# Front-phase rebalancing: early low-half split moved to GpSimd, per-pair mirror assignment, PE warm-up matmuls moved and lengthened

A Trainium2 kernel in raw Bass, reviewed for correctness before it was run.

## The reference

~~~python
import numpy as np
import jax
import jax.numpy as jnp
def _softmax(x, axis=-1):
    return jax.nn.softmax(x, axis=axis)
def _gelu(x):
    return jax.nn.gelu(x, approximate=True)
def _silu(x):
    return jax.nn.silu(x)
def _sigmoid(x):
    return jax.nn.sigmoid(x)
def _layernorm(x, axis=-1, eps=1e-05):
    m = jnp.mean(x, axis=axis, keepdims=True)
    v = jnp.var(x, axis=axis, keepdims=True)
    return (x - m) / jnp.sqrt(v + eps)
def _scatter_add(tgt, idx, src, axis=0):
    return tgt.at[idx].add(src)
def _segment_sum(src, seg, n):
    return jax.ops.segment_sum(src, seg, n)
kernel_name = 'mk_adj_preln_d1_adj_r2_3937d6'
def setup_inputs(seed: int=0):
    np.random.seed(seed)
    _w = jnp.asarray
    def _rec_inputs():
        import jax
        import jax.numpy as jnp
        _gk = jax.random.key(seed)
        x = 7.22e-05 + 1 * jax.random.normal(jax.random.fold_in(_gk, 1), (8, 2048, 128), jnp.float32)
        _a = jax.random.bernoulli(jax.random.fold_in(_gk, 2), 0.000976562, (2048, 2048))
        _a = jnp.logical_or(_a, jnp.swapaxes(_a, -1, -2))
        _a = jnp.logical_or(_a, jnp.eye(2048, dtype=bool))
        _af = _a.astype(jnp.float32)
        _af = _af * jax.random.uniform(jax.random.fold_in(_gk, 3), (2048, 2048), jnp.float32, 0.05, 0.119748)
        adj = _af
        return (x, adj)
    x, adj = _rec_inputs()
    def _L0_gnn_setup():
        import jax, jax.numpy as jnp
        import numpy as np
        B, N, F_IN, F_OUT = (8, 2048, 128, 128)
        key = jax.random.key(seed)
        k1, k2, k3 = jax.random.split(key, 3)
        H = jax.random.normal(k1, (B, N, F_IN), dtype=jnp.float32)
        W = jax.random.normal(k2, (F_IN, F_OUT), dtype=jnp.float32) * (1.0 / np.sqrt(F_IN))
        A = jax.random.normal(k3, (N, N), dtype=jnp.float32) * (1.414 * np.sqrt(2.0 / (N + N)))
        return {'H': H, 'W': W, 'A': A}
    _L0_gnn_all = _L0_gnn_setup()
    _L0_gnn_in = {k: v for k, v in _L0_gnn_all.items() if k in ('W',)}
    del _L0_gnn_all
    return {'x': x, 'adj': adj, 'L0_gnn_W': _L0_gnn_in['W']}
def reference(x, adj, L0_gnn_W):
    import jax
    import jax.numpy as jnp
    def _L0_gnn_ref(H, W, A):
        import jax, jax.numpy as jnp
        import numpy as np
        B, N, F_IN, F_OUT = (8, 2048, 128, 128)
        HW = jnp.einsum('bnf,fo->bno', H, W)
        A_norm = jax.nn.relu((A + A.T) * 0.5)
        D = jnp.sum(A_norm, axis=1)
        D_safe = jnp.where(D > 0, D, 1.0)
        d_inv_sqrt = jnp.where(D > 0, D_safe ** (-0.5), 0.0)
        DAD = d_inv_sqrt[:, None] * A_norm * d_inv_sqrt[None, :]
        L_norm = jnp.eye(N, dtype=H.dtype) - DAD
        out = jnp.einsum('nm,bmo->bno', L_norm, HW)
        return jax.nn.relu(out)
    h = jnp.maximum(_layernorm(x, axis=-1), 0.0)
    x = x + _L0_gnn_ref(h, L0_gnn_W, adj)
    return x
_drawn_inputs = setup_inputs
def setup_inputs(seed=0):
    import zlib
    import numpy as np
    out = dict(_drawn_inputs(seed))
    spreads = {}
    factors = {}
    for name, (base, spread) in spreads.items():
        noise = np.random.default_rng([zlib.crc32(name.encode()), seed]).standard_normal(out[name].shape)
        drawn = base * np.exp(spread * noise) if base else spread * noise
        out[name] = jnp.asarray(drawn.astype(out[name].dtype))
    for name, factor in factors.items():
        out[name] = (out[name] * factor).astype(out[name].dtype)
    return out
~~~

## The kernel before

This version passed the check below.

Parts that the change does not touch are left out, as marked.

~~~python
from contextlib import ExitStack
import concourse.bass as bass
from concourse import mybir
from concourse.alu_op_type import AluOpType as ALU
F32 = mybir.dt.float32
F16 = mybir.dt.float16
U32 = mybir.dt.uint32
ACT = mybir.ActivationFunctionType
AX_X = mybir.AxisListType.X
P = 128
GRP = 4
WIDE = GRP * P
EPS = 1e-5
H_SCALE = 2.0 ** 10
W_SCALE = 2.0 ** 10
G_SCALE = 2.0 ** -16
L_EXP = 11
DVE_MIRRORS = (1, 3)
LN_BATCH = 2
LN_SLOTS = 4
LN_OPS = 7
LN_RING = 3
STAT_AHEAD = 11
LN_STEPS = (1, 3, 4, 5)
SPARES = 2
LEAD = 6
PAIR = 2
IDLE_TURNS = 7
W_AT = (7, 10)
ADD_AT = (9, 12)
STORE_AT = (11, 14)
FIRST_W_AT = (3, 6)
FORM_AT = (1, 3, 5)
FORM_HI = (2, 4, 6)
FORM_LO = (3, 5, 7)
FORM_OUT = (5, 7, 9)
CHAIN_HI = (3, 4, 5)
CHAIN_LO = (4, 5, 6)
PAIR_AT = (4, 5)
SUM_AT = (2, 5, 6)
W_PART_AT = ((4, 3), (6, 3), (7, 4), (8, 4))
ACCS = 6
SUMS = 3
FORM_SLOTS = 4
PLAIN_ACCS = 4
def gnn_layer(nc, x, adj, w, out):
    B, N, F = x.shape
    T = N // P
    G = T // GRP
    QUARTERS = B // PAIR
    UNITS = T // PAIR
    HALF = T // 2
    PLAIN = QUARTERS * G // 2
    SLOTS = T * PLAIN
    PLAIN_TILES = PLAIN * PAIR
    TILES = 2 * PLAIN_TILES
    STEPS = T * G // 2
    PIECES = G * T
    T3_FROM = PIECES - HALF
    ORDER = [1, 2, 6, 3, 5, 7, 4]
    PARTS = QUARTERS * len(ORDER)
    assert (QUARTERS, F, w.shape[1]) == (4, P, P)
    steps = [(0, 0), (0, 1), (1, 1), (0, 2), (1, 2), (0, 3), (1, 3), (2, 3), (2, 2), (3, 3)]
    pairs = [s for s, (i, j) in enumerate(steps) if i < j]
    done = {p: min(p + 1, len(steps) - 1) for p in pairs}
    mirrors_at = {s: [p for p in pairs if done[p] == s] for s in range(len(steps))}
    FRONT = len(steps)
    x_step = [0, 0, 1, 1, 2, 2, 3, 4]
    stat_slot = [-9, -9, -8, -8, -7, -7, -6, -5]
    h_slot = [-7, -6, -5, -5, -4, -4, 0, 0]
    h_slot += [13, 15, 18, 20, 23, 25, 28, 31]
    h_slot += [T * 2 + 1 + 4 * k for k in range(UNITS)] + [T * 4 + 1 + 4 * k for k in range(UNITS)]
    stat_slot += [max(h_slot[UNITS + k - k % LN_BATCH] - STAT_AHEAD, 0) + k % LN_BATCH for k in range(3 * UNITS)]
    pair_slot = {stat_slot[u]: u // LN_BATCH for u in range(UNITS + LN_BATCH - 1, QUARTERS * UNITS, LN_BATCH)}
    form_slot = [33 + 10 * i for i in range(HALF)]
    first_pair_slot = [T * (PLAIN - 1) + 2, T * (PLAIN - 1) + 7]
    h_at, stat_at = {}, {}
    for u in range(QUARTERS * UNITS):
        h_at.setdefault(h_slot[u], []).append(u)
# ... lines 80 to 93 left out
    t_forms = nc.dram_tensor("t_forms", (3, HALF, P, 2 * WIDE), F16, kind="Internal").ap()
    with ExitStack() as ctx:
        def sb(name, shape, dt=F32):
            return ctx.enter_context(nc.sbuf_tensor(name, shape, dt))
        def sem(name):
            return ctx.enter_context(nc.semaphore(name))
        S = sb("S", [P, T, N])
# ... lines 101 to 126 left out
        ps = ctx.enter_context(nc.psum_tensor("ps", [P, 8, WIDE], F32))
# ... lines 128 to 131 left out
        T_BANK, XN_BANK = 4, 5
# ... lines 133 to 206 left out
        max_ready = sem("max_ready")
        max_turned = sem("max_turned")
        d_ready = sem("d_ready")
        stats_raw = sem("stats_raw")
        stats_ready = sem("stats_ready")
        ln_chain = sem("ln_chain")
        ln_v_ready = sem("ln_v_ready")
        ln_root = sem("ln_root")
        ln_inverse = sem("ln_inverse")
        xn_ready = sem("xn_ready")
        h_hi_ready = sem("h_hi_ready")
        h_lo_ready = sem("h_lo_ready")
        s_diag = sem("s_diag")
        l_hi_ready = sem("l_hi_ready")
        l_lo_ready = sem("l_lo_ready")
        acc_done = sem("acc_done")
        g_hi_ready = sem("g_hi_ready")
        g_lo_ready = sem("g_lo_ready")
        prod_done = sem("prod_done")
        prod_taken = sem("prod_taken")
        dsv_ready = sem("dsv_ready")
# ... lines 228 to 249 left out
        prod_scaled = sem("prod_scaled")
        def wait_x(eng, u):
            if u < 2 * UNITS:
                eng.wait_ge(x_in[u], 16 * PAIR)
            else:
                eng.wait_ge(x2_in[u % 4], 16 * PAIR * ((u - 2 * UNITS) // 4 + 1))
        def wait_xn(eng, u):
            if u < UNITS:
                eng.wait_ge(xn_ready, u + 1)
            else:
                eng.wait_ge(xn2_ready, u - UNITS + 1)
        def acc_bank(e):
            if e < PLAIN_TILES:
                return e % PLAIN_ACCS
            q, c = (e - PLAIN_TILES) // 4, (e - PLAIN_TILES) % 4
            return part_bank(q, [2, 3, 7, 4][c])
        def part_at(q, k):
            return len(ORDER) * q + ORDER.index(k)
        def part_bank(q, k):
            return part_at(q, k) % ACCS
        def wait_sum(eng, e):
            if e < PLAIN_TILES:
                eng.wait_ge(acc_done, e + 1)
            else:
                q, c = (e - PLAIN_TILES) // 4, (e - PLAIN_TILES) % 4
                eng.wait_ge([c11_ready, c12_ready, c22_ready, c21_ready][c], q + 1)
        def wait_spilled(eng):
            for s in t_out:
                eng.wait_ge(s, 16 * 3 * HALF // FORM_SLOTS)
        def pair_in(r):
            q, k = r // len(ORDER), r % len(ORDER)
# ... lines 281 to 306 left out
        def _(sp):
# ... lines 308 to 316 left out
            def store_sums(e):
                b, g = tile_of(e)
                sp.wait_ge(sum_ready, e + 1)
                sp.dma_start(out_rows[b, g],
                             sums[:, e % SUMS, :].rearrange("p (i f) -> p i f", i=GRP)).then_inc(out_done[e % SUMS], 16)
            def load_adj(i, j):
                sp.dma_start(S[:, GRP * i:GRP * (i + 1), j * WIDE:(j + 1) * WIDE],
                             adj_v[i][:, :, j * WIDE:(j + 1) * WIDE]).then_inc(adj_in[i][j], 16)
            sp.dma_start(w_raw, w).then_inc(w_in, 16)
            for s, (i, j) in enumerate(steps):
                load_adj(i, j)
                if i < j:
                    load_adj(j, i)
                for u in range(UNITS):
                    if x_step[u] == s:
                        load_x(u)
            for u in range(UNITS, 2 * UNITS):
                load_x(u)
            for e in range(SUMS):
                load_sums(e)
            def reload_x(k):
                sp.wait_ge(h_hi_ready, k + 1)
                sp.wait_ge(h_lo_ready, k + 1)
                if k >= 4:
                    sp.wait_ge(x2_in[k % 4], 16 * PAIR * (k // 4))
                load_x(2 * UNITS + k)
            def spill_form(n):
                sp.wait_ge(t_hi_ready, n + 1)
                sp.wait_ge(t_lo_ready, n + 1)
                sp.dma_start(t_forms[n % 3, n // 3], form16[:, n % FORM_SLOTS, :]).then_inc(t_out[n % FORM_SLOTS], 16)
            def reload_form(f):
                wait_spilled(sp)
                mt, g = piece_of([T, 0, T + HALF][f])
                lo, hi = slice(2 * g * WIDE, (2 * g + 1) * WIDE), slice((2 * g + 1) * WIDE, (2 * g + 2) * WIDE)
                back = t_forms[f].rearrange("i p (h c) -> h p i c", h=2)
                own = HALF - SPARES if f == 2 else HALF
                sp.dma_start(L16[:, mt:mt + own, hi], back[0, :, 0:own]).then_inc(t_in[f], 16)
                if own < HALF:
                    sp.dma_start(L16[:, T - SPARES:T, WIDE:2 * WIDE], back[0, :, own:HALF]).then_inc(t_in[f], 16)
                sp.dma_start(L16[:, mt:mt + HALF, lo], back[1]).then_inc(t_in[f], 16)
            def result(e):
                store_sums(e)
                if e + SUMS < TILES:
                    sp.wait_ge(out_done[e % SUMS], 16 * (e // SUMS + 1))
                    load_sums(e + SUMS)
            for k in range(UNITS):
                reload_x(k)
            for tau in range(SLOTS):
# ... lines 365 to 369 left out
                for i in range(HALF):
                    for f in range(3):
                        if form_slot[i] + FORM_OUT[f] == tau:
                            spill_form(3 * i + f)
            sp.wait_ge(acc_done, PLAIN_TILES - PAIR)
            reload_form(1)
            sp.wait_ge(acc_done, PLAIN_TILES)
            reload_form(0)
            reload_form(2)
# ... lines 379 to 383 left out
        def _(pool):
# ... lines 385 to 389 left out
            def normalise(first, part=0):
# ... lines 391 to 396 left out
                if early or part == 0:
                    pool.wait_ge(stats_ready, first + LN_BATCH)
                    if first >= UNITS + 3 * LN_BATCH:
                        pool.wait_ge(xn2_ready, first - 2 * LN_BATCH - UNITS)
                    done = ln_chain if early else ln_v_ready
                    nc.gpsimd.tensor_scalar(v, var, 1.0, EPS, ALU.mult, ALU.add).then_inc(done, 1)
                    nc.gpsimd.tensor_scalar(neg_mean, mean, -1.0, 0.0, ALU.mult, ALU.add).then_inc(done, 1)
                if early:
                    pool.wait_ge(ln_chain, at + 1)
                    nc.gpsimd.tensor_tensor(y, v, mhalf[:], ALU.pow).then_inc(ln_chain, 1)
                    pool.wait_ge(ln_chain, at + 3)
                elif part == 0:
                    return
                else:
                    pool.wait_ge(ln_inverse, k - UNITS // LN_BATCH + 1)
                nc.gpsimd.tensor_tensor(t, v, y, ALU.mult).then_inc(ln_chain, 1)
                pool.wait_ge(ln_chain, at + LN_OPS - 3)
                nc.gpsimd.tensor_tensor(t, t, y, ALU.mult).then_inc(ln_chain, 1)
                pool.wait_ge(ln_chain, at + LN_OPS - 2)
                nc.gpsimd.tensor_scalar(t, t, -0.5 * H_SCALE, 1.5 * H_SCALE, ALU.mult, ALU.add).then_inc(ln_chain, 1)
                pool.wait_ge(ln_chain, at + LN_OPS - 1)
                nc.gpsimd.tensor_tensor(y, y, t, ALU.mult).then_inc(ln_chain, 1)
                pool.wait_ge(ln_chain, at + LN_OPS)
                if not early:
                    nc.gpsimd.tensor_tensor(neg_mean, neg_mean, y, ALU.mult).then_inc(rstd_ready, 1)
                    return
                for u in range(first, first + LN_BATCH):
                    for b in range(GRP):
                        c = (u - first) * GRP + b
                        last = nc.gpsimd.tensor_scalar(xn_buf(u, b, b + 1), x_buf(u, b, b + 1), neg_mean[:, c:c + 1],
                                                       y[:, c:c + 1], ALU.add, ALU.mult)
                    last.then_inc(xn_ready, 1)
            def scale_rows(g):
                if g >= 2:
                    pool.wait_ge(prod_taken, PLAIN_TILES - PAIR * (4 - g) + PAIR)
                nc.gpsimd.tensor_tensor(
                    dsv[:, g % 2, :].rearrange("p (i f) -> p i f", i=GRP),
                    svec[:].unsqueeze(1).to_broadcast([P, GRP, P]),
                    dpos[:, GRP * g:GRP * (g + 1)].unsqueeze(2).to_broadcast([P, GRP, P]),
                    ALU.mult).then_inc(dsv_ready, 1)
            def add_x(e):
                pool.wait_ge(prod_taken, e + 1)
                pool.wait_ge(sums_in[e % SUMS], 16 * (e // SUMS + 1))
                nc.gpsimd.tensor_tensor(sums[:, e % SUMS, :], res[:, e % 2, :], sums[:, e % SUMS, :],
                                        ALU.add).then_inc(sum_ready, 1)
            for u in range(0, UNITS, LN_BATCH):
                normalise(u)
            pool.wait_ge(d_ready, 2)
            for g in range(2):
                scale_rows(g)
            for tau in range(SLOTS):
                if tau - LN_STEPS[0] in pair_slot:
                    normalise(pair_slot[tau - LN_STEPS[0]] * LN_BATCH)
                if tau - LN_STEPS[3] in pair_slot:
                    normalise(pair_slot[tau - LN_STEPS[3]] * LN_BATCH, 1)
                s = tau // T
                if s and tau % T in ADD_AT:
                    add_x(PAIR * (s - 1) + ADD_AT.index(tau % T))
            scale_rows(2)
            add_x(PLAIN_TILES - 2)
            add_x(PLAIN_TILES - 1)
            scale_rows(3)
        @block.scalar
        def _(act):
            act.wait_ge(ident_ready, 1)
            nc.scalar.activation(gmax[:, 3:4], ident[:, 0:1], ACT.Sqrt)
            def relu_s(s, k):
                i, j = steps[s]
                n = GRP * j + k
                act.wait_ge(a_added, GRP * s + k + 1)
                piece = S[:, n, i * WIDE:(i + 1) * WIDE]
                nc.scalar.activation(piece, piece, ACT.Relu, accum_out=deg_part[:, n, i:i + 1]).then_inc(s_ready, 1)
            def take_mirror(s, k):
                i, j = steps[s]
                r = GRP * i + k
                act.wait_ge(m_turned, GRP * pairs.index(s) + k + 1)
                nc.scalar.activation(S[:, r, j * WIDE:(j + 1) * WIDE], ps[:, 4 + k, :], ACT.Copy,
                                     accum_out=deg_part[:, r, j:j + 1]).then_inc(m_taken_act, 1)
            def take_root(k):
                v, t = (lnt[:, k % LN_RING, i, :] for i in (1, 3))
                act.wait_ge(ln_v_ready, 2 * (k - UNITS // LN_BATCH) + 2)
                nc.scalar.activation(t, v, ACT.Sqrt).then_inc(ln_root, 1)
            def normalise(u):
                k = u // LN_BATCH
                neg_mean, y = (lnt[:, k % LN_RING, i, :] for i in (0, 2))
                act.wait_ge(rstd_ready, k - UNITS // LN_BATCH + 1)
                if u > UNITS:
                    act.wait_ge(h_lo_ready, u)
                for b in range(GRP):
                    c = u % LN_BATCH * GRP + b
                    last = nc.scalar.activation(xn_buf(u, b, b + 1), x_buf(u, b, b + 1), ACT.Relu,
                                                bias=neg_mean[:, c:c + 1], scale=y[:, c:c + 1])
                last.then_inc(xn2_ready, 1)
            def split_h_hi(u):
                wait_xn(act, u)
                nc.scalar.activation(hbuf[:, u, 0, :], xn_buf(u), ACT.Relu).then_inc(h_hi_ready, 1)
            def split_l_hi(t):
                if t >= SPARES:
                    act.wait_ge(l_lo_ready, t - SPARES + 1)
                mt, g = piece_of(t)
                if mt // GRP == g:
                    act.wait_ge(s_diag, mt + 1)
                if t >= T3_FROM:
                    act.wait_ge(t3_ready, t - T3_FROM + 1)
                    nc.scalar.activation(l_hi(t), s_piece(t), ACT.Copy).then_inc(l_hi_ready, 1)
                else:
# ... lines 503 to 506 left out
            def split_t_hi(n):
                act.wait_ge(t_ready, n + 1)
                if n >= FORM_SLOTS:
                    act.wait_ge(t_out[n % FORM_SLOTS], 16 * (n // FORM_SLOTS))
                nc.scalar.activation(form16[:, n % FORM_SLOTS, 0:WIDE], ps[:, T_BANK, :], ACT.Copy).then_inc(t_hi_ready, 1)
            def split_pair_hi(n):
                q, p = n // (UNITS // 2), n % (UNITS // 2)
                act.wait_ge(s_chain, 5 * (n + 1))
                if q:
                    act.wait_ge(part_done, part_at(q - 1, 3) + 1)
                else:
                    act.wait_ge(acc_done, PLAIN_TILES - PAIR)
                for a in range(2):
                    last = nc.scalar.activation(a_home(q, a, 0, p), pair_buf[:, :, 2 * a * P:2 * (a + 1) * P], ACT.Copy)
                last.then_inc(s_hi_ready, 1)
            def copy_p1(q):
                act.wait_ge(part_done, len(ORDER) * q + 1)
                if q:
                    act.wait_ge(c22_ready, q)
                else:
                    wait_spilled(act)
                nc.scalar.activation(p1_v, summed(q, 1), ACT.Copy).then_inc(p1_copied, 1)
            def split_g_hi(e):
                wait_sum(act, e)
                if e >= 2:
                    act.wait_ge(prod_done, e - 1)
                nc.scalar.activation(g16[:, e % 2, 0, :], ps[:, acc_bank(e), :], ACT.Copy,
                                     scale=G_SCALE).then_inc(g_hi_ready, 1)
            for s in range(len(steps)):
                for k in range(GRP):
                    relu_s(s, k)
                    for p in mirrors_at[s]:
                        if k not in DVE_MIRRORS:
                            take_mirror(p, k)
                for u in h_at.get(s - FRONT, []):
                    split_h_hi(u)
            act.wait_ge(deg_safe, 1)
            nc.scalar.activation(deg[:, 1, :], dsafe[:], ACT.Sqrt).then_inc(deg_root, 1)
            act.wait_ge(d_ready, 1)
            for t in range(LEAD):
                split_l_hi(t)
            for tau in range(SLOTS):
                s = tau // T
                if s and tau % T < PAIR:
                    split_g_hi(PAIR * (s - 1) + tau % T)
                if tau + LEAD < STEPS:
                    split_l_hi(tau + LEAD)
                if tau - LN_STEPS[1] in pair_slot:
# ... lines 555 to 589 left out
        def _(dve):
# ... lines 591 to 615 left out
            def take_mirror(s, k):
# ... lines 617 to 619 left out
                nc.vector.tensor_scalar(S[:, r, j * WIDE:(j + 1) * WIDE], ps[:, 4 + k, :], 0.0, None, ALU.max, ALU.add,
                                        accum_out=deg_part[:, r, j:j + 1]).then_inc(m_taken_dve, 1)
            def take_diag(mt):
                d = S[:, mt, mt * P:(mt + 1) * P]
                nc.vector.scalar_tensor_tensor(d, ident[:], dminus[:, mt:mt + 1], d, ALU.mult, ALU.add).then_inc(s_diag, 1)
            def split_l_lo(t):
                dve.wait_ge(l_hi_ready, t + 1)
                if t >= T3_FROM:
                    nc.vector.tensor_tensor(l_lo(t), s_piece(t), l_hi(t), ALU.subtract).then_inc(l_lo_ready, 1)
                else:
                    mt = piece_of(t)[0]
                    nc.vector.scalar_tensor_tensor(l_lo(t), s_piece(t), dneg[:, mt:mt + 1], l_hi(t), ALU.mult,
                                                   ALU.subtract).then_inc(l_lo_ready, 1)
            def form_t(n):
                i, f = n // 3, n % 3
# ... lines 635 to 641 left out
                else:
                    mt = i + HALF
                    nc.vector.scalar_tensor_tensor(t, s_piece(chain_of(["B22", "B21"][f - 1], i)), dneg[:, mt:mt + 1], t,
                                                   ALU.mult, ALU.subtract).then_inc(t_ready, 1)
            def third_form(i):
                mt = i + HALF
                dve.wait_ge(t_ready, 3 * i + 1)
                b12 = s_piece(chain_of("T3", i))
                nc.vector.scalar_tensor_tensor(b12, s_piece(chain_of("B22", i)), dneg[:, mt:mt + 1], b12, ALU.mult,
                                               ALU.subtract).then_inc(t3_ready, 1)
            def split_t_lo(n):
                dve.wait_ge(t_hi_ready, n + 1)
                nc.vector.tensor_tensor(form16[:, n % FORM_SLOTS, WIDE:2 * WIDE], ps[:, T_BANK, :],
                                        form16[:, n % FORM_SLOTS, 0:WIDE], ALU.subtract).then_inc(t_lo_ready, 1)
            def combine_pair(n):
                q, p = n // (UNITS // 2), n % (UNITS // 2)
                u = q * UNITS + 2 * p
                dve.wait_ge(h_lo_ready, UNITS * QUARTERS)
                if n:
                    dve.wait_ge(s_lo_ready, n)
                else:
                    wait_spilled(dve)
                nc.vector.tensor_tensor(pair_buf, hbuf[:, u:u + 2, 0, :], hbuf[:, u:u + 2, 1, :], ALU.add).then_inc(s_chain, 1)
                a11, a21, a12, a22 = (pair_buf[:, :, i * P:(i + 1) * P] for i in range(4))
                s3, s1, s4, s2 = a11, a21, a12, a22
                dve.wait_ge(s_chain, 5 * n + 1)
                nc.vector.tensor_tensor(s3, a11, a21, ALU.subtract).then_inc(s_chain, 1)
                dve.wait_ge(s_chain, 5 * n + 2)
                nc.vector.tensor_tensor(s1, a21, a22, ALU.add).then_inc(s_chain, 1)
                dve.wait_ge(s_chain, 5 * n + 3)
                nc.vector.tensor_tensor(s2, a22, s3, ALU.subtract).then_inc(s_chain, 1)
                dve.wait_ge(s_chain, 5 * n + 4)
                nc.vector.tensor_tensor(s4, a12, s2, ALU.subtract).then_inc(s_chain, 1)
            def split_pair_lo(n):
                q, p = n // (UNITS // 2), n % (UNITS // 2)
                dve.wait_ge(s_hi_ready, n + 1)
                for a in range(2):
                    last = nc.vector.tensor_tensor(a_home(q, a, 1, p), pair_buf[:, :, 2 * a * P:2 * (a + 1) * P],
                                                   a_home(q, a, 0, p), ALU.subtract)
                last.then_inc(s_lo_ready, 1)
            def sum_c11(q):
                dve.wait_ge(p1_copied, q + 1)
# ... lines 684 to 709 left out
            def take_product(e):
                dve.wait_ge(prod_done, e + 1)
                slot, count = dsv_slot(e)
                dve.wait_ge(dsv_ready, count)
                if e >= 2:
                    dve.wait_ge(sum_ready, e - 1)
                nc.vector.scalar_tensor_tensor(res[:, e % 2, :], ps[:, 6 + e % 2, :], 0.0, dsv[:, slot, :],
                                               ALU.max, ALU.mult).then_inc(prod_taken, 1)
            def finish_product(e):
                dve.wait_ge(prod_done, e + 1)
                slot, count = dsv_slot(e)
                dve.wait_ge(dsv_ready, count)
                dve.wait_ge(sum_ready, e)
                dve.wait_ge(sums_in[e % SUMS], 16 * (e // SUMS + 1))
# ... lines 724 to 729 left out
            dve.wait_ge(w_in, 16)
            nc.vector.scalar_tensor_tensor(w_abs, w_raw, -1.0, w_raw, ALU.mult, ALU.max).then_inc(w_chain, 1)
            dve.wait_ge(w_summed, 1)
            nc.vector.tensor_scalar(w_sum, ps[:, 6, 0:P], 1e-30, None, ALU.max).then_inc(w_chain, 1)
            dve.wait_ge(w_chain, 3)
            nc.vector.tensor_scalar(w_sum.bitcast(U32), w_sum.bitcast(U32), 0x7F800000, None,
# ... lines 736 to 740 left out
            nc.vector.scalar_tensor_tensor(w_sb, w_raw, W_SCALE, w_inv, ALU.mult, ALU.mult).then_inc(w_chain, 1)
            dve.wait_ge(w_chain, 6)
            nc.vector.tensor_copy(w16[:, 0, :], w_sb).then_inc(w_chain, 1)
            dve.wait_ge(w_chain, 7)
            nc.vector.tensor_tensor(w16[:, 1, :], w_sb, w16[:, 0, :], ALU.subtract).then_inc(w_chain, 1)
            for s in range(len(steps)):
                for k in range(GRP):
                    add_transposed(s, k)
                for p in mirrors_at[s]:
                    for k in DVE_MIRRORS:
                        take_mirror(p, k)
                for u in stat_at.get(s - FRONT, []):
                    statistics(u)
                for u in h_at.get(s - 1 - FRONT, []):
                    split_h_lo(u)
            D, root, y, t = (deg[:, i, :] for i in range(4))
            top, scale, unscale = (gmax[:, i:i + 1] for i in range(3))
            dve.wait_ge(s_ready, GRP * len(steps))
            dve.wait_ge(m_taken_act, (GRP - len(DVE_MIRRORS)) * len(pairs))
            dve.wait_ge(m_taken_dve, len(DVE_MIRRORS) * len(pairs))
            nc.vector.reduce_sum(D, deg_part, AX_X).then_inc(deg_chain, 1)
            dve.wait_ge(deg_chain, 1)
            nc.vector.scalar_tensor_tensor(dsafe[:], D, 0.0, D, ALU.is_le, ALU.add).then_inc(deg_safe, 1)
            dve.wait_ge(deg_safe, 1)
            nc.vector.reduce_max(top, dsafe[:], AX_X).then_inc(max_ready, 1)
            nc.vector.tensor_scalar(dminus[:], dsafe[:], -1.0, None, ALU.mult).then_inc(deg_chain, 1)
            dve.wait_ge(deg_root, 1)
            nc.vector.reciprocal(y, root).then_inc(deg_chain, 1)
            dve.wait_ge(deg_chain, 3)
# ... lines 770 to 784 left out
            dve.wait_ge(deg_chain, 10)
            nc.vector.tensor_scalar(dneg[:], y, scale, -2.0 ** (L_EXP - 64), ALU.mult, ALU.mult).then_inc(d_ready, 1)
            nc.vector.tensor_scalar(dpos[:], y, unscale, 2.0 ** (64 - L_EXP), ALU.mult, ALU.mult).then_inc(d_ready, 1)
            dve.wait_ge(d_ready, 1)
            for tau in range(SLOTS):
                s = tau // T
                if tau == 0:
                    for t in range(LEAD):
                        take_diag(t + 1)
                        split_l_lo(t)
                    nc.vector.tensor_scalar(npos[:], dneg[:], -1.0, None, ALU.mult).then_inc(d_ready, 1)
                if s and tau % T < PAIR:
                    split_g_lo(PAIR * (s - 1) + tau % T)
                if tau + LEAD < STEPS:
                    split_l_lo(tau + LEAD)
                if s and tau % T in W_AT:
                    take_product(PAIR * (s - 1) + W_AT.index(tau % T))
                for u in h_at.get(tau, []):
                    split_h_lo(u)
                if tau < HALF - LEAD - 1:
                    take_diag(tau + LEAD + 1)
                if tau - LN_STEPS[2] in pair_slot:
                    invert_root(pair_slot[tau - LN_STEPS[2]])
                for u in stat_at.get(tau, []):
                    statistics(u)
                for i in range(HALF):
                    for f in range(3):
                        if form_slot[i] + FORM_LO[f] == tau:
                            split_t_lo(3 * i + f)
                    for f in range(3):
                        if form_slot[i] + FORM_AT[f] == tau:
                            if i == 0 and f == 0:
                                dve.wait_ge(d_ready, 3)
                            if f == 0:
                                take_diag(HALF + i)
# ... lines 820 to 866 left out
        def _(pe):
            pe.wait_ge(w_chain, 2)
            nc.tensor.matmul(ps[:, 6, 0:P], ones, w_abs, start=True, stop=True).then_inc(w_summed, 1)
            pe.wait_ge(ident_ready, 1)
            def turn_adj(s, k):
                i, j = steps[s]
                n = GRP * j + k
                if s:
                    pe.wait_ge(a_added, GRP * (s - 1) + k + 1)
                for q in range(GRP):
                    last = nc.tensor.transpose(ps[:, k, q * P:(q + 1) * P], S[:, GRP * i + q, n * P:(n + 1) * P], ident[:])
                last.then_inc(a_turned, 1)
            def turn_mirror(s, k):
                i, j = steps[s]
                r, p = GRP * i + k, pairs.index(s)
                if p:
                    if k in DVE_MIRRORS:
                        pe.wait_ge(m_taken_dve, len(DVE_MIRRORS) * (p - 1) + DVE_MIRRORS.index(k) + 1)
                    else:
                        by_act = [q for q in range(GRP) if q not in DVE_MIRRORS]
                        pe.wait_ge(m_taken_act, len(by_act) * (p - 1) + by_act.index(k) + 1)
                for q in range(GRP):
                    last = nc.tensor.transpose(ps[:, 4 + k, q * P:(q + 1) * P], S[:, GRP * j + q, r * P:(r + 1) * P], ident[:])
                last.then_inc(m_turned, 1)
            for s, (i, j) in enumerate(steps):
                pe.wait_ge(adj_in[i][j], 16)
                if i < j:
                    pe.wait_ge(adj_in[j][i], 16)
                for k in range(GRP):
                    turn_adj(s, k)
                for p in mirrors_at[s]:
                    pe.wait_ge(s_ready, GRP * (p + 1))
                    for k in range(GRP):
                        turn_mirror(p, k)
            def keep_busy(bank):
                for i in range(IDLE_TURNS):
                    nc.tensor.matmul(ps[:, bank, :], hbuf[:, 0, 0, 0:P], hbuf[:, 0, 0, :], start=True, stop=True)
            pe.wait_ge(a_added, GRP * len(steps))
            pe.wait_ge(h_hi_ready, 1)
            keep_busy(0)
            pe.wait_ge(max_ready, 1)
            nc.tensor.transpose(ps[:, 4, 0:P], gmax[:, 0:1].to_broadcast([P, P]), ident[:]).then_inc(max_turned, 1)
            keep_busy(1)
            def products(s, mt):
                q, g = s // 2, s % 2
                u, t = q * UNITS + mt % UNITS, g * T + mt
                for b in range(PAIR):
                    e = PAIR * s + b
                    if mt == 0 and e >= PLAIN_ACCS:
                        pe.wait_ge(g_lo_ready, e - PLAIN_ACCS + 1)
                    acc, at = ps[:, acc_bank(e), :], (mt // UNITS * PAIR + b) * P
                    h_hi, h_lo = (hbuf[:, u, i, at:at + P] for i in range(2))
# ... lines 919 to 921 left out
                    if mt == T - 1:
                        last.then_inc(acc_done, 1)
            def part(q, k, i):
                starts, ends = i == 0, i == HALF - 1
# ... lines 926 to 931 left out
                if ends:
                    last.then_inc(part_done, 1)
            def wait_part(q, k):
                r = part_at(q, k)
                if r < PLAIN_ACCS:
                    pe.wait_ge(g_lo_ready, PLAIN_TILES - PLAIN_ACCS + r + 1)
                elif r == T_BANK:
                    pe.wait_ge(t_lo_ready, 3 * HALF)
                elif r == XN_BANK:
                    pe.wait_ge(h_lo_ready, UNITS * QUARTERS)
                else:
                    q0, k0 = (r - ACCS) // len(ORDER), ORDER[(r - ACCS) % len(ORDER)]
                    if k0 in (1, 6, 5):
                        pe.wait_ge({1: p1_copied, 6: w_ready, 5: v_ready}[k0], q0 + 1)
                    else:
                        pe.wait_ge(g_lo_ready, PLAIN_TILES + 4 * q0 + [2, 3, 7, 4].index(k0) + 1)
                if q == 0 and k in (4, 5, 6):
                    f = {5: 0, 6: 1, 4: 2}[k]
                    pe.wait_ge(t_in[f], 48 if f == 2 else 32)
                if q == 0 and k == 1:
                    pe.wait_ge(l_lo_ready, T3_FROM)
            def multiply_w(e):
                pe.wait_ge(g_lo_ready, e + 1)
                if e == 0:
                    pe.wait_ge(w_chain, 8)
                if e >= 2:
                    pe.wait_ge(prod_taken if e - 2 < PLAIN_TILES else sum_ready, e - 1)
                for i in range(GRP):
                    acc, cols = ps[:, 6 + e % 2, i * P:(i + 1) * P], slice(i * P, (i + 1) * P)
                    nc.tensor.matmul(acc, g16[:, e % 2, 0, cols], w16[:, 0, :], start=True, stop=False)
                    nc.tensor.matmul(acc, g16[:, e % 2, 0, cols], w16[:, 1, :], start=False, stop=False)
                    last = nc.tensor.matmul(acc, g16[:, e % 2, 1, cols], w16[:, 0, :], start=False, stop=True)
                last.then_inc(prod_done, 1)
            for s in range(PLAIN):
                for mt in range(T):
                    if s < 2:
                        pe.wait_ge(l_lo_ready, s * T + mt + 1)
                    if s % 2 == 0 and mt < UNITS:
                        pe.wait_ge(h_lo_ready, s // 2 * UNITS + mt + 1)
                    products(s, mt)
                    if s and mt in W_AT:
                        multiply_w(PAIR * (s - 1) + W_AT.index(mt))
            for r in range(PARTS):
                q, k = r // len(ORDER), r % len(ORDER)
                wait_part(q, ORDER[k])
                for i in range(HALF):
                    if ORDER[k] in (3, 5, 6, 7) and i % 2 == 0:
                        pe.wait_ge(s_lo_ready, UNITS // 2 * q + i // 2 + 1)
                    if q == 0 and ORDER[k] == 7:
                        pe.wait_ge(l_lo_ready, T3_FROM + i + 1)
                    part(q, ORDER[k], i)
                    for e in w_at(r, i):
                        multiply_w(e)
            multiply_w(TILES - 1)
_INS = ["x", "adj", "L0_gnn_W"]
def kernel(**inputs):
# ... lines 988 to 993 left out
    for name in _INS:
        a = _np.ascontiguousarray(inputs[name])
        arrays[f"in_{name}_dram"] = a
        args.append(nc.dram_tensor(f"in_{name}_dram", a.shape, _mybir.dt.from_np(a.dtype), kind="ExternalInput").ap())
    x = arrays["in_x_dram"]
    out = nc.dram_tensor("out_0_dram", x.shape, _mybir.dt.from_np(x.dtype), kind="ExternalOutput").ap()
# ... lines 1000 to 1003 left out
~~~

## The change

The change shortens the front of the kernel by taking the low-half split of the first eight LayerNorm units off the Vector engine. GpSimd now applies the ReLU in place and subtracts the fp16 high half itself, signalling through `xn_raw` and `h_lo_early`. The mirror assignment becomes a per-pair table, units 6 and 7 are split while the degree chain runs, and the first two `scale_rows` calls move into the slot loop. The PE warm-up matmuls start as soon as the Vector mirrors are taken, in a bank they have freed, so that the array is at full clock when the products begin.

~~~diff
--- before.py
+++ after.py
@@ -14,9 +14,9 @@
 H_SCALE = 2.0 ** 10
 W_SCALE = 2.0 ** 10
 G_SCALE = 2.0 ** -16
 L_EXP = 11
-DVE_MIRRORS = (1, 3)
+DVE_MIRRORS = [(1, 3), (1, 3), (1, 3), (1, 3), (1, 3), (1, 3)]
 LN_BATCH = 2
 LN_SLOTS = 4
 LN_OPS = 7
 LN_RING = 3
@@ -24,9 +24,9 @@
 LN_STEPS = (1, 3, 4, 5)
 SPARES = 2
 LEAD = 6
 PAIR = 2
-IDLE_TURNS = 7
+IDLE_TURNS = (8, 8)
 W_AT = (7, 10)
 ADD_AT = (9, 12)
 STORE_AT = (11, 14)
 FIRST_W_AT = (3, 6)
@@ -40,8 +40,11 @@
 SUM_AT = (2, 5, 6)
 W_PART_AT = ((4, 3), (6, 3), (7, 4), (8, 4))
 ACCS = 6
 SUMS = 3
+EARLY_LO = {2: [0, 1], 4: [2, 3], 6: [4, 5, 6, 7]}
+DSV_AT = (9, 12)
+LATE_H = -0.5
 FORM_SLOTS = 4
 PLAIN_ACCS = 4
 def gnn_layer(nc, x, adj, w, out):
     B, N, F = x.shape
@@ -62,13 +65,20 @@
     assert (QUARTERS, F, w.shape[1]) == (4, P, P)
     steps = [(0, 0), (0, 1), (1, 1), (0, 2), (1, 2), (0, 3), (1, 3), (2, 3), (2, 2), (3, 3)]
     pairs = [s for s, (i, j) in enumerate(steps) if i < j]
     done = {p: min(p + 1, len(steps) - 1) for p in pairs}
+    assert len(DVE_MIRRORS) == len(pairs)
+    def by_dve(s, k):
+        p = pairs.index(s)
+        return sum(len(ks) for ks in DVE_MIRRORS[:p]) + DVE_MIRRORS[p].index(k) + 1
+    def by_act(s, k):
+        p = pairs.index(s)
+        return sum(GRP - len(ks) for ks in DVE_MIRRORS[:p]) + [c for c in range(GRP) if c not in DVE_MIRRORS[p]].index(k) + 1
     mirrors_at = {s: [p for p in pairs if done[p] == s] for s in range(len(steps))}
     FRONT = len(steps)
     x_step = [0, 0, 1, 1, 2, 2, 3, 4]
     stat_slot = [-9, -9, -8, -8, -7, -7, -6, -5]
-    h_slot = [-7, -6, -5, -5, -4, -4, 0, 0]
+    h_slot = [-7, -6, -5, -5, -4, -4, LATE_H, LATE_H]
     h_slot += [13, 15, 18, 20, 23, 25, 28, 31]
     h_slot += [T * 2 + 1 + 4 * k for k in range(UNITS)] + [T * 4 + 1 + 4 * k for k in range(UNITS)]
     stat_slot += [max(h_slot[UNITS + k - k % LN_BATCH] - STAT_AHEAD, 0) + k % LN_BATCH for k in range(3 * UNITS)]
     pair_slot = {stat_slot[u]: u // LN_BATCH for u in range(UNITS + LN_BATCH - 1, QUARTERS * UNITS, LN_BATCH)}
@@ -212,10 +222,12 @@
         ln_chain = sem("ln_chain")
         ln_v_ready = sem("ln_v_ready")
         ln_root = sem("ln_root")
         ln_inverse = sem("ln_inverse")
+        xn_raw = sem("xn_raw")
         xn_ready = sem("xn_ready")
         h_hi_ready = sem("h_hi_ready")
+        h_lo_early = sem("h_lo_early")
         h_lo_ready = sem("h_lo_ready")
         s_diag = sem("s_diag")
         l_hi_ready = sem("l_hi_ready")
         l_lo_ready = sem("l_lo_ready")
@@ -257,8 +269,13 @@
             if u < UNITS:
                 eng.wait_ge(xn_ready, u + 1)
             else:
                 eng.wait_ge(xn2_ready, u - UNITS + 1)
+        def wait_h_lo(eng, count):
+            if count <= UNITS:
+                eng.wait_ge(h_lo_early, count)
+            else:
+                eng.wait_ge(h_lo_ready, count - UNITS)
         def acc_bank(e):
             if e < PLAIN_TILES:
                 return e % PLAIN_ACCS
             q, c = (e - PLAIN_TILES) // 4, (e - PLAIN_TILES) % 4
@@ -335,9 +352,9 @@
             for e in range(SUMS):
                 load_sums(e)
             def reload_x(k):
                 sp.wait_ge(h_hi_ready, k + 1)
-                sp.wait_ge(h_lo_ready, k + 1)
+                wait_h_lo(sp, k + 1)
                 if k >= 4:
                     sp.wait_ge(x2_in[k % 4], 16 * PAIR * (k // 4))
                 load_x(2 * UNITS + k)
             def spill_form(n):
@@ -424,9 +441,11 @@
                     for b in range(GRP):
                         c = (u - first) * GRP + b
                         last = nc.gpsimd.tensor_scalar(xn_buf(u, b, b + 1), x_buf(u, b, b + 1), neg_mean[:, c:c + 1],
                                                        y[:, c:c + 1], ALU.add, ALU.mult)
-                    last.then_inc(xn_ready, 1)
+                    last.then_inc(xn_raw, 1)
+                    pool.wait_ge(xn_raw, u + 1)
+                    nc.gpsimd.tensor_scalar(xn_buf(u), xn_buf(u), 0.0, None, ALU.max).then_inc(xn_ready, 1)
             def scale_rows(g):
                 if g >= 2:
                     pool.wait_ge(prod_taken, PLAIN_TILES - PAIR * (4 - g) + PAIR)
                 nc.gpsimd.tensor_tensor(
@@ -438,14 +457,20 @@
                 pool.wait_ge(prod_taken, e + 1)
                 pool.wait_ge(sums_in[e % SUMS], 16 * (e // SUMS + 1))
                 nc.gpsimd.tensor_tensor(sums[:, e % SUMS, :], res[:, e % 2, :], sums[:, e % SUMS, :],
                                         ALU.add).then_inc(sum_ready, 1)
+            def split_h_lo(u):
+                pool.wait_ge(h_hi_ready, u + 1)
+                nc.gpsimd.tensor_tensor(hbuf[:, u, 1, :], xn_buf(u), hbuf[:, u, 0, :], ALU.subtract).then_inc(h_lo_early, 1)
             for u in range(0, UNITS, LN_BATCH):
                 normalise(u)
-            pool.wait_ge(d_ready, 2)
-            for g in range(2):
-                scale_rows(g)
+                for v in EARLY_LO.get(u, []):
+                    split_h_lo(v)
             for tau in range(SLOTS):
+                if tau in DSV_AT:
+                    if tau == DSV_AT[0]:
+                        pool.wait_ge(d_ready, 2)
+                    scale_rows(DSV_AT.index(tau))
                 if tau - LN_STEPS[0] in pair_slot:
                     normalise(pair_slot[tau - LN_STEPS[0]] * LN_BATCH)
                 if tau - LN_STEPS[3] in pair_slot:
                     normalise(pair_slot[tau - LN_STEPS[3]] * LN_BATCH, 1)
@@ -480,9 +505,9 @@
                 k = u // LN_BATCH
                 neg_mean, y = (lnt[:, k % LN_RING, i, :] for i in (0, 2))
                 act.wait_ge(rstd_ready, k - UNITS // LN_BATCH + 1)
                 if u > UNITS:
-                    act.wait_ge(h_lo_ready, u)
+                    wait_h_lo(act, u)
                 for b in range(GRP):
                     c = u % LN_BATCH * GRP + b
                     last = nc.scalar.activation(xn_buf(u, b, b + 1), x_buf(u, b, b + 1), ACT.Relu,
                                                 bias=neg_mean[:, c:c + 1], scale=y[:, c:c + 1])
@@ -535,14 +560,16 @@
             for s in range(len(steps)):
                 for k in range(GRP):
                     relu_s(s, k)
                     for p in mirrors_at[s]:
-                        if k not in DVE_MIRRORS:
+                        if k not in DVE_MIRRORS[pairs.index(p)]:
                             take_mirror(p, k)
                 for u in h_at.get(s - FRONT, []):
                     split_h_hi(u)
             act.wait_ge(deg_safe, 1)
             nc.scalar.activation(deg[:, 1, :], dsafe[:], ACT.Sqrt).then_inc(deg_root, 1)
+            for u in h_at.get(LATE_H, []):
+                split_h_hi(u)
             act.wait_ge(d_ready, 1)
             for t in range(LEAD):
                 split_l_hi(t)
             for tau in range(SLOTS):
@@ -655,9 +682,9 @@
                                         form16[:, n % FORM_SLOTS, 0:WIDE], ALU.subtract).then_inc(t_lo_ready, 1)
             def combine_pair(n):
                 q, p = n // (UNITS // 2), n % (UNITS // 2)
                 u = q * UNITS + 2 * p
-                dve.wait_ge(h_lo_ready, UNITS * QUARTERS)
+                wait_h_lo(dve, UNITS * QUARTERS)
                 if n:
                     dve.wait_ge(s_lo_ready, n)
                 else:
                     wait_spilled(dve)
@@ -746,19 +773,17 @@
             for s in range(len(steps)):
                 for k in range(GRP):
                     add_transposed(s, k)
                 for p in mirrors_at[s]:
-                    for k in DVE_MIRRORS:
+                    for k in DVE_MIRRORS[pairs.index(p)]:
                         take_mirror(p, k)
                 for u in stat_at.get(s - FRONT, []):
                     statistics(u)
-                for u in h_at.get(s - 1 - FRONT, []):
-                    split_h_lo(u)
             D, root, y, t = (deg[:, i, :] for i in range(4))
             top, scale, unscale = (gmax[:, i:i + 1] for i in range(3))
             dve.wait_ge(s_ready, GRP * len(steps))
-            dve.wait_ge(m_taken_act, (GRP - len(DVE_MIRRORS)) * len(pairs))
-            dve.wait_ge(m_taken_dve, len(DVE_MIRRORS) * len(pairs))
+            dve.wait_ge(m_taken_act, sum(GRP - len(ks) for ks in DVE_MIRRORS))
+            dve.wait_ge(m_taken_dve, sum(len(ks) for ks in DVE_MIRRORS))
             nc.vector.reduce_sum(D, deg_part, AX_X).then_inc(deg_chain, 1)
             dve.wait_ge(deg_chain, 1)
             nc.vector.scalar_tensor_tensor(dsafe[:], D, 0.0, D, ALU.is_le, ALU.add).then_inc(deg_safe, 1)
             dve.wait_ge(deg_safe, 1)
@@ -799,9 +824,10 @@
                     split_l_lo(tau + LEAD)
                 if s and tau % T in W_AT:
                     take_product(PAIR * (s - 1) + W_AT.index(tau % T))
                 for u in h_at.get(tau, []):
-                    split_h_lo(u)
+                    if u >= UNITS:
+                        split_h_lo(u)
                 if tau < HALF - LEAD - 1:
                     take_diag(tau + LEAD + 1)
                 if tau - LN_STEPS[2] in pair_slot:
                     invert_root(pair_slot[tau - LN_STEPS[2]])
@@ -879,13 +905,12 @@
             def turn_mirror(s, k):
                 i, j = steps[s]
                 r, p = GRP * i + k, pairs.index(s)
                 if p:
-                    if k in DVE_MIRRORS:
-                        pe.wait_ge(m_taken_dve, len(DVE_MIRRORS) * (p - 1) + DVE_MIRRORS.index(k) + 1)
+                    if k in DVE_MIRRORS[p - 1]:
+                        pe.wait_ge(m_taken_dve, by_dve(pairs[p - 1], k))
                     else:
-                        by_act = [q for q in range(GRP) if q not in DVE_MIRRORS]
-                        pe.wait_ge(m_taken_act, len(by_act) * (p - 1) + by_act.index(k) + 1)
+                        pe.wait_ge(m_taken_act, by_act(pairs[p - 1], k))
                 for q in range(GRP):
                     last = nc.tensor.transpose(ps[:, 4 + k, q * P:(q + 1) * P], S[:, GRP * j + q, r * P:(r + 1) * P], ident[:])
                 last.then_inc(m_turned, 1)
             for s, (i, j) in enumerate(steps):
@@ -897,17 +922,17 @@
                 for p in mirrors_at[s]:
                     pe.wait_ge(s_ready, GRP * (p + 1))
                     for k in range(GRP):
                         turn_mirror(p, k)
-            def keep_busy(bank):
-                for i in range(IDLE_TURNS):
+            def keep_busy(bank, turns):
+                for i in range(turns):
                     nc.tensor.matmul(ps[:, bank, :], hbuf[:, 0, 0, 0:P], hbuf[:, 0, 0, :], start=True, stop=True)
-            pe.wait_ge(a_added, GRP * len(steps))
+            pe.wait_ge(m_taken_dve, sum(len(ks) for ks in DVE_MIRRORS))
             pe.wait_ge(h_hi_ready, 1)
-            keep_busy(0)
+            keep_busy(5, IDLE_TURNS[0])
             pe.wait_ge(max_ready, 1)
             nc.tensor.transpose(ps[:, 4, 0:P], gmax[:, 0:1].to_broadcast([P, P]), ident[:]).then_inc(max_turned, 1)
-            keep_busy(1)
+            keep_busy(5, IDLE_TURNS[1])
             def products(s, mt):
                 q, g = s // 2, s % 2
                 u, t = q * UNITS + mt % UNITS, g * T + mt
                 for b in range(PAIR):
@@ -937,9 +962,9 @@
                     pe.wait_ge(g_lo_ready, PLAIN_TILES - PLAIN_ACCS + r + 1)
                 elif r == T_BANK:
                     pe.wait_ge(t_lo_ready, 3 * HALF)
                 elif r == XN_BANK:
-                    pe.wait_ge(h_lo_ready, UNITS * QUARTERS)
+                    wait_h_lo(pe, UNITS * QUARTERS)
                 else:
                     q0, k0 = (r - ACCS) // len(ORDER), ORDER[(r - ACCS) % len(ORDER)]
                     if k0 in (1, 6, 5):
                         pe.wait_ge({1: p1_copied, 6: w_ready, 5: v_ready}[k0], q0 + 1)
@@ -966,9 +991,9 @@
                 for mt in range(T):
                     if s < 2:
                         pe.wait_ge(l_lo_ready, s * T + mt + 1)
                     if s % 2 == 0 and mt < UNITS:
-                        pe.wait_ge(h_lo_ready, s // 2 * UNITS + mt + 1)
+                        wait_h_lo(pe, s // 2 * UNITS + mt + 1)
                     products(s, mt)
                     if s and mt in W_AT:
                         multiply_w(PAIR * (s - 1) + W_AT.index(mt))
             for r in range(PARTS):
~~~

## The check

The check is the build for the chip, then a run in the instruction-level simulator with its race detector on. The run must end, and the outputs must be finite and agree with the reference within bounds. The ways it can end:

A. it passes
B. a data race: two accesses to the same memory (SBUF, PSUM or DRAM) that nothing orders, a PSUM bank conflict among them
C. a semaphore race: a wait that different increments can meet, or an increment or clear that is not ordered with a wait and can change what the wait sees
D. deadlock or hang: instructions wait on each other for ever, whether the build finds the cycle, the simulator stops, or the run times out
E. NaN or inf turns up in an output or on the way
F. wrong values: finite, but they differ from the reference by more than the check allows
G. a read of memory that was never written or still holds another tile's data, or an access out of bounds
H. the build refuses the kernel: no space, an operand or instruction that the hardware rules do not allow, or a check of the builder such as low-precision accumulation
I. the chip stops the program with an error

## The review, before the run

**Early low halves.** GpSimd increments `h_lo_early` eight times, in the order 0..7 given by `EARLY_LO`. Vector now increments `h_lo_ready` only for units 8..31, since its slot loop has `if u >= UNITS`. `wait_h_lo` maps a count up to 8 to the first semaphore and a larger count to `count - UNITS` on the second, so 32 becomes 24, which matches. `combine_pair` waits only for those 24, but Vector has already passed `sum_ready` waits, which GpSimd raises after all its early splits. Safe.

**In-place ReLU.** The four block writes end in `xn_raw`. GpSimd waits for `u + 1`, then applies max and raises `xn_ready`. ScalarE reads through `wait_xn`. `reload_x` waits for both halves before it overwrites the slot. The subtraction without a max is right because the buffer already holds the ReLU. Safe.

**Deadlock.** GpSimd waits for `h_hi_ready` 1 and 2 after `normalise(2)`; ScalarE gives them at steps 3 and 4 and needs only `xn_ready` 1 and 2. Units 2 to 5 follow the same pattern at steps 5 and 6. Units 6 and 7 are split under `LATE_H` after `deg_root`, which needs nothing that follows in GpSimd. The key -0.5 never equals an integer slot, so neither unit is split twice. No cycle found.

**Mirrors.** All six table entries are (1, 3). `by_dve(pairs[p - 1], k)` gives 2(p-1)+index+1, as before, and the totals are 12 and 12. Safe.

**dsv.** `scale_rows(0)` and `scale_rows(1)` run at slots 9 and 12. The first `take_product` is at slot 23 and waits for `dsv_ready`. Safe.

**Banks 0 to 3 and 4.** The `a_added` wait before the warm-up is gone. The first product writes bank 0 after `l_lo_ready` 1, which Vector raises after its last `add_transposed`. The maximum's transpose into bank 4 follows `max_ready`, which follows the `m_taken_act` wait. Safe.

**Bank 5 deserves the least trust.** The warm-up moved from banks 0 and 1, which PE itself used next, to bank 5. `pe.wait_ge(m_taken_dve, ...)` covers the earlier Vector reads of mirror k=1. The later user is the problem: `T_BANK, XN_BANK = 4, 5`. The guard `elif r == XN_BANK: wait_h_lo(pe, UNITS * QUARTERS)` shows that the normalised rows of units 8 and up live in this bank. ScalarE writes them in its `normalise(u)`, which waits for `rstd_ready` and, only `if u > UNITS`, for the previous low half. Unit 8 therefore has no wait that protects the bank.

The first `keep_busy(5, IDLE_TURNS[0])` precedes the transpose that raises `max_turned`. Vector waits for that, and ScalarE is then behind `d_ready`. The second, `keep_busy(5, IDLE_TURNS[1])`, comes after that increment. The next visible PE increment is `acc_done` at mt = 15 of s = 0, which ScalarE first awaits in `split_g_hi(0)` at slot 16.

Unit 8 has `h_slot` 13. Its statistics end at slot 3, the root is taken at 6, inverted at 7, and GpSimd finishes at 8. ScalarE must therefore write bank 5 by slot 13. The visible parts of that chain (`stats_ready`, `ln_v_ready`, `ln_root`, `ln_inverse`, `rstd_ready`) pass only through Vector, GpSimd and ScalarE. `split_l_hi` waits on `l_lo_ready` and `s_diag`, both from Vector. No edge from the second set of eight matmuls reaches ScalarE.

In time, eight 512-column matmuls take roughly 2 to 4 us, well before slot 13, so the values would probably be right. A detector that asks for an ordering would still see two engines writing one bank unordered. The Trainium skill's PSUM page requires guarding by bank and quadrant across engines.

**Build and numerics.** GpSimd operands are all in SBUF, and the subtraction has the mixed fp32/fp16 form used elsewhere. Two more semaphores should fit. The warm-up results are never read.

Chances: A 24, B 66, C 2, D 3, E 1, F 1, G 1, H 2, I 0.

Forecast: B

## The result

The version failed with a data race.

~~~text
PsumBankConflict: PSUM bank conflict (core 0): Activation WRITE(ps) and the earlier PE WRITE(ps) both use PSUM bank 5, partitions 0-31, and nothing orders them: the earlier instruction is PE instruction #274 and engine Activation is only synchronized with PE instructions through #266. Two engines may not access one 2048-byte PSUM bank within the same 32-partition quadrant at the same time, reads included and whether or not their bytes overlap (here partitions 0-127 on PE and 0-127 on Activation): the bank is one single-ported RAM per partition and the hardware does not arbitrate. On trn2 the NEFF runs to completion and NRT reports TRAINIUM_NC_ERROR_TYPE_PSUM_COLLISION (NRT_EXEC_COMPLETED_WITH_ERR, code 1004), a colliding read can return corrupted data and a colliding Activation or DVE write is mostly dropped; measured for every pairing of a PE write, an Activation read or write and a DVE read or write in one block, clean across quadrants and across banks. Order the two with a semaphore wait, or put them on different banks. (neuron-cc's scheduler fences such pairs, in a pass concourse does not run; Tile serializes the accesses to each PSUM bank.)
Prior Instruction I-3321 :  PE Matmult out=[dt.float32@ps_set+2560:[[4096, 128], [1, 512]]] in=[dt.float16@hbuf_set:[[32768, 128], [1, 512]], dt.float16@hbuf_set:[[32768, 128], [1, 128]]] start_tensor_calc=True stop_tensor_calc=True tile_size=(128, 128) tile_position=(0, 0) 
Current Instruction I-920 : ACT Activation wait:S[rstd_ready]>=1 out=[dt.float32@ps_set+2560:[[4096, 128], [1, 128]]] in=[dt.float32@hbuf_set+12288:[[16384, 128], [1, 128]], dt.float32@lnt_set+32:[[96, 128], [1, 1]], dt.float32@lnt_set+48:[[96, 128], [1, 1]], 0] func=ActivationFunctionType.Relu 
~~~

## The repair

A later version passed the same check. Against the failing version:

~~~diff
--- before.py
+++ after.py
@@ -922,22 +922,22 @@
                 for p in mirrors_at[s]:
                     pe.wait_ge(s_ready, GRP * (p + 1))
                     for k in range(GRP):
                         turn_mirror(p, k)
             def keep_busy(bank, turns):
                 for i in range(turns):
                     nc.tensor.matmul(ps[:, bank, :], hbuf[:, 0, 0, 0:P], hbuf[:, 0, 0, :], start=True, stop=True)
             pe.wait_ge(m_taken_dve, sum(len(ks) for ks in DVE_MIRRORS))
             pe.wait_ge(h_hi_ready, 1)
-            keep_busy(5, IDLE_TURNS[0])
+            keep_busy(7, IDLE_TURNS[0])
             pe.wait_ge(max_ready, 1)
             nc.tensor.transpose(ps[:, 4, 0:P], gmax[:, 0:1].to_broadcast([P, P]), ident[:]).then_inc(max_turned, 1)
-            keep_busy(5, IDLE_TURNS[1])
+            keep_busy(7, IDLE_TURNS[1])
             def products(s, mt):
                 q, g = s // 2, s % 2
                 u, t = q * UNITS + mt % UNITS, g * T + mt
                 for b in range(PAIR):
                     e = PAIR * s + b
                     if mt == 0 and e >= PLAIN_ACCS:
                         pe.wait_ge(g_lo_ready, e - PLAIN_ACCS + 1)
                     acc, at = ps[:, acc_bank(e), :], (mt // UNITS * PAIR + b) * P
                     h_hi, h_lo = (hbuf[:, u, i, at:at + P] for i in range(2))
~~~

## Why

The fault is the bank given to the second set of warm-up matmuls:

`keep_busy(5, IDLE_TURNS[1])`

Bank 5 is also the bank of the normalised rows (`T_BANK, XN_BANK = 4, 5`). ScalarE writes those rows for units 8 and up. The message confirms the address: both outputs start at `ps_set+2560`, and 2560 / 512 columns is bank 5.

The PE numbers can be counted out, taking matmuls and transposes alone and starting at 1:

- The weight sum `matmul(ps[:, 6, 0:P], ones, w_abs, ...)` is 1.
- `turn_adj` makes 10 steps × 4 × 4 = 160 transposes, which reaches 161.
- `turn_mirror` makes 6 pairs × 4 × 4 = 96, which reaches 257.
- The first `keep_busy` makes 8, which reaches 265.
- The transpose of `gmax` is 266, and it carries `then_inc(max_turned, 1)`.
- The second `keep_busy` makes 8: numbers 267 to 274.

This matches the message: ScalarE "is only synchronized with PE instructions through #266", and the earlier instruction is #274. The last PE event known to ScalarE is `max_turned`. It evidently arrives through Vector's degree chain and `act.wait_ge(d_ready, 1)`; the Vector lines in between are left out. The eight matmuls after #266 raise no semaphore.

The conflicting write is the first block of unit 8. Its wait is `rstd_ready` >= 1, which is `k - UNITS // LN_BATCH + 1` for k = 4. Its bias and scale at `lnt_set+32` and `+48` are ring slot 4 % 3 = 1. In the lines shown, that wait comes through Vector, GpSimd and ScalarE, with no PE increment after #266. The other guard, `if u > UNITS: wait_h_lo(act, u)`, is skipped for u = 8.

Before the change the same unsignalled matmuls existed, seven of them, in bank 1. PE itself accumulates there next, and ScalarE reads the bank only after `acc_done`, which a later PE instruction raises. The order was therefore inherited. Moving to bank 5 handed the next use to another engine.

The repair changes two literals: both `keep_busy` calls now name bank 7. Earlier, bank 7 held mirror k = 3. The table gives it to Vector in every pair, and `pe.wait_ge(m_taken_dve, ...)` covers it. Afterwards PE writes the bank again, in `multiply_w` for odd e at `ps[:, 6 + e % 2, ...]`. In the lines shown, Vector reads it after `prod_done`, raised by those later matmuls. This is a cure: the next access by another engine is now ordered after the warm-up.

Only the second call is named by the message. The first call's matmuls end at #265, before the ordered #266. Leaving that call on bank 5 and moving only the second is the smallest repair the evidence suggests (not run). Keeping bank 5 and making ScalarE wait, before unit 8, on an increment from the last warm-up matmul should also work (not run).

The early low halves on GpSimd, `xn_raw`, the mirror table, `LATE_H` and `DSV_AT` have nothing to do with it: they are unchanged in the version that passed. The change from 7 to 8 turns does not matter to the ordering either.

## On a chip

It would do harm if the matmuls ran after ScalarE's write and overwrote the rows before they were used, or if the two writes overlapped in time: the Trainium skill's PSUM page says that a TensorE write and a ScalarE write in one bank and quadrant raise `PSUM_COLLISION` and that the colliding ScalarE write is mostly dropped, which would corrupt normalised rows. The tensor engine page's 216 to 427 ns per 512-column matmul gives about 1.7 to 3.4 us for the eight, and ScalarE has several slots of work before unit 8, so either looks unlikely, but no code shown forbids it. No chip run is shown.

## The review in hindsight

The review named the fault exactly: the bank, the second `keep_busy`, ScalarE as the other writer, and unit 8 as the first trip.

The step that decided it was asking who uses bank 5 next, not only who used it last. It closed the earlier mirror reads with `pe.wait_ge(m_taken_dve, ...)`, then found the later owner in `T_BANK, XN_BANK = 4, 5`.

It then split the two warm-up calls by the one PE increment between them: the first "precedes the transpose that raises `max_turned`", while the second "comes after that increment". The message draws the same boundary between #266 and #274. It also saw that `if u > UNITS` leaves unit 8 without the guard that the later units have.

The definition of `xn_buf` and ScalarE's loop lines that call `normalise` are left out. The review inferred the bank from the `XN_BANK` guard in `wait_part`, and the message's output address bears that out. It also kept time apart from order: it judged that the values would probably be right and still forecast a race.

## What to carry to other kernels

Filler work whose result nobody reads still writes its PSUM bank, so moving it to another bank needs the same two checks as real work: who used the bank before, and who uses it next. If the next user is another engine, find a semaphore raised by the last filler matmul or by a later matmul, transpose or drain of PE, and check that this engine waits for it, directly or through another engine, before it touches the bank; an increment on an instruction before the last filler matmul does not order that matmul. For unsignalled PE filler, check that the bank's earlier users on other engines have finished, and that other engines wait, directly or through another engine, for a signal of a later PE matmul, transpose or drain before they touch the bank.
